# A change to a kernel

A Trainium2 kernel in raw Bass. Each change is traced through the code before it is run; then its result is given, and at the end why.

## The inputs

From the reference program:

~~~python
kernel_name = 'mk_cond_resid_d4_seqx_r8_055f47'
~~~

The reference program's inputs, by name, type and shape:

~~~text
x: float32 [8, 128, 512]
itok_B_2_6: int32 [8]
itok_B_1_7: int32 [8]
itok_B_0_23: int32 [8]
itok_Bx16_0_63: int32 [8, 16]
itok_B_207_1644: int32 [8]
L0_cond_W_gate: float32 [1376, 512]
L0_cond_W_up: float32 [1376, 512]
L0_cond_W_down: float32 [512, 1376]
L0_cond_A_gate: float32 [1, 16, 16, 512]
L0_cond_B_gate: float32 [1, 16, 1376, 16]
L0_cond_A_up: float32 [1, 16, 16, 512]
L0_cond_B_up: float32 [1, 16, 1376, 16]
L0_cond_A_down: float32 [1, 16, 16, 1376]
L0_cond_B_down: float32 [1, 16, 512, 16]
L1_cond_weight: float32 [512, 512]
L1_cond_bias: float32 [512]
L1_cond_lora_a_weights: float32 [8, 16, 512]
L1_cond_lora_b_weights: float32 [8, 512, 16]
L1_cond_scaling_factors: float32 [8]
L2_cond_W: float32 [512, 512]
L2_cond_b: float32 [512]
L2_cond_lora_As: float32 [32, 512, 16]
L2_cond_lora_Bs: float32 [32, 16, 512]
L3_cond_Wq: float32 [4096, 512]
L3_cond_Wk: float32 [1024, 512]
L3_cond_Wv: float32 [1024, 512]
L3_cond_Wo: float32 [512, 4096]
L3_cond_q_norm_w: float32 [128]
L3_cond_k_norm_w: float32 [128]
L3_cond_k_cache: float32 [64, 32, 8, 128]
L3_cond_v_cache: float32 [64, 32, 8, 128]
~~~

## The kernel

This version passes the check below. Parts that the changes do not touch are left out, as marked.

~~~python
from collections import namedtuple
from contextlib import ExitStack
import numpy as np
import concourse.bass as bass
from concourse import mybir
F32 = mybir.dt.float32
F32R = mybir.dt.float32r
I32 = mybir.dt.int32
F16 = mybir.dt.float16
ALU = mybir.AluOpType
ACT = mybir.ActivationFunctionType
AX = mybir.AxisListType
P = 128
B, S, H = 8, 128, 512
KT = H // P
R = 16
# ... lines 17 to 20 left out
BLK = 4
NT = B * S
TB = BLK * S
D, HQ, HK = 128, 32, 8
REP = HQ // HK
PAGES, PSIZE, NPP = 64, 32, 16
L = NPP * PSIZE
LT = L // P
NK = L + S
JT = NK // P
G = 2
NPAIR = HK // G
HP = G * REP
NH = HP + G
# ... lines 35 to 39 left out
FIRST = 1
ROUND = 1.5 * 2.0 ** 23
NRING = 8
BLOCK = 32
NCHUNK = 3 * KT + HP
PASSES = ((0, 0), (0, 1), (1, 0))
HALF = REP // 2
LIFT = 15.0 * float(np.log(2.0))
class Count:
    def __init__(self, sem, base=0):
        self.sem, self.base, self.n = sem, base, 0
# ... lines 51 to 53 left out
    def value(self, back=0):
        return self.base + (self.n - back)
def build_program(nc, a):
# ... lines 57 to 61 left out
    with ctx:
        def sem(name):
            return ctx.enter_context(nc.semaphore(name))
        def tensor(scope, name, shape, dt=F32):
            return scope.enter_context(nc.sbuf_tensor(name, shape, dt))
        bank = [ctx.enter_context(nc.psum_tensor(f"bank{i}", [P, 512], F32)) for i in range(2)]
        wide = [ctx.enter_context(nc.psum_tensor(f"wide{i}", [P, 1024], F32)) for i in range(2)]
        tail = [ctx.enter_context(nc.psum_tensor(f"tail{i}", [P, 512], F32)) for i in range(2)]
# ... lines 70 to 93 left out
        ss, var, rs, nt = (tensor(ctx, n, [P, NH]) for n in ("ss", "var", "rs", "nt"))
# ... lines 95 to 164 left out
        s_init = [sem(f"out_started{c}") for c in range(2)]
# ... lines 166 to 248 left out
        with nc.Block() as block:
            @block.sync
            def _(sp):
# ... lines 252 to 266 left out
                own = adapter_of(0, R)
# ... lines 268 to 287 left out
                own = adapter_of(1, 8)
# ... lines 289 to 294 left out
                own = adapter_of(2, 32)
# ... lines 296 to 343 left out
            def _(pool):
                prepare, low_weights, number_keys, split_keys, clear_bias, run_attention = attention.gpsimd(pool)
# ... lines 346 to 387 left out
                def rest_low(h):
# ... lines 389 to 392 left out
            def _(pe):
# ... lines 394 to 533 left out
                def fourth_quarter():
                    layer_quarter(5, 3, w2_hl, True).then_inc(s_grp, 1)
# ... lines 536 to 556 left out
            def _(act_e):
                ac = nc.scalar
# ... lines 559 to 723 left out
            def _(dve):
                step = Count(s_dve)
                v = nc.vector
                def then(ins):
                    step.inc(ins)
                    dve.wait_ge(s_dve, step.value())
# ... lines 730 to 792 left out
                def update(stage, bias, quarters=range(KT)):
                    c = stage % 2
                    for h in quarters:
                        dve.wait_ge(s_grp, stage * KT + h + 1)
                        if bias is None:
                            ins = v.tensor_tensor(xT[:, h, half(c)], quarter(stage, h), xT[:, h, half(c)], ALU.add)
                        else:
                            ins = v.scalar_tensor_tensor(xT[:, h, half(c)], quarter(stage, h), bias[:, h:h + 1], xT[:, h, half(c)], ALU.add, ALU.add)
# ... lines 801 to 840 left out
                angle, turned = trig_out[:, 0, :, :], trig_out[:, 1, :, :]
# ... lines 842 to 979 left out
def build_attention(nc, a, tensor, sem, bank, wide, tail, ident, seq_f, table, prime, ss, var, rs, nt, mx, nm, den, rden, rden_rows, q_scale,
                    tick, xT, xh, x_tok, rope_all, token_place, s_x1, s_xl, s_ropemade, s_ropest, s_xs, s_xlast, s_init, m_full, m_free, s_grp,
                    x_scratch, rope_scratch, share_scratch, out):
    def place(offset, name, shape, dt=F32):
        with ExitStack() as at:
            if offset:
                tensor(at, f"before_{name}", [P, offset // 4])
            return tensor(at, name, shape, dt)
    wkvT = place(0, "wkvT", [P, 2, KT, 2 * G * D], F32R)
    wqT = [place(o, f"wq{i}T", [P, 2, KT, REP * D], F32R) for i, o in enumerate((16384, 94208))]
    w_ring = [place(32768 + i * 2048 if i < 6 else 151552 + (i - 6) * 2048, f"w_ring{i}", [P, H]) for i in range(NRING)]
    prT = [place(o, f"prT{i}", [P, REP, JT, S], F32R) for i, o in enumerate((45056, 77824))]
    vt = [place(o, f"vt{i}", [P, JT, G * D], F32R) for i, o in enumerate((55296, 88064))]
    woT = [place(o, f"woT{i}", [P, HP, H], F32R) for i, o in enumerate((61440, 118784))]
    oT = place(110592, "oT", [P, G, 2, REP * S], F32R)
    pr = [place(135168 + h * 2560 if h < 6 else 163840 + (h - 6) * 2560, f"pr{h}", [P, NK]) for h in range(REP, HP)]
# ... lines 996 to 1009 stand in the diff
    rope = place(196608, "rope", [P, 4, D])
# ... lines 1011 to 1017 stand in the diff
    s_k = sem("cached_keys_loaded")
    s_v = sem("cached_values_loaded")
    s_carry = sem("pool_waits_carried")
# ... lines 1021 to 1023 left out
    s_step = sem("dve_step3")
    s_wl = [sem(f"weight_chunk_loaded{i}") for i in range(NRING)]
    s_whi = sem("weight_chunk_high_part_ready")
    s_wlo = sem("weight_chunk_low_part_ready")
    s_yfree = sem("last_share_stored")
    s_vnew = sem("new_values_copied")
    s_vhi = sem("values_high_part_ready")
# ... lines 1031 to 1038 stand in the diff
    s_nm = sem("negative_max_ready")
    s_exp = sem("exp_done")
    s_rden = sem("denominator_ready")
    s_den = sem("one_over_denominators_stored")
# ... lines 1043 to 1045 left out
    s_o = sem("values_copied")
    s_y = sem("out_share_full")
    s_yadd = sem("out_share_copied")
    s_out = sem("out_share_stored")
    s_last = sem("last_out_loaded")
    s_lastadd = sem("last_share_added")
    s_laststored = sem("last_out_stored")
    s_ohi = sem("values_high_part_copied")
# ... lines 1054 to 1056 left out
    s_rest = sem("probs_second_part_ready")
    s_turned = [[sem(f"probs_part{i}_turned{k}") for i in range(2)] for k in range(2)]
    s_th = [sem(f"turned_probs_high_part_ready{k}") for k in range(2)]
    s_tl = sem("turned_probs_low_part_ready")
    s_seen = sem("probs_seen_by_sync")
    c_full = [sem(f"chunk_full{i}") for i in range(2)]
    c_free = [sem(f"chunk_free{i}") for i in range(2)]
    FRONT, BACK = (3, 3), (1, 0)
    NHIGH = 3
    NSTEP = 16
    TURNED = 2
    TURN = [FRONT[i] + BACK[i] for i in range(2)]
# ... lines 1069 to 1074 left out
    def chunks_done(pair, count):
        return pair * NCHUNK + count
# ... lines 1077 to 1083 left out
    def late(extra, h):
        if extra == "next":
            return [h + 7] if 2 <= h < 5 else []
        return [h + 14] if extra == "out" and 2 <= h < 6 else []
    def chunk_pair(pair, extra):
        return pair + 1 if extra == "next" else pair
    k_pages = a["k_pages"]
    v_pages = a["v_pages"]
# ... lines 1092 to 1109 stand in the diff
    def gpsimd(pool):
        def load_x(b):
            nc.gpsimd.dma_start(xTb[:, :, :, :].rearrange("p i k c -> p (i k c)"),
                                x_scratch[bass.ds(b, 1)].rearrange("o p n -> (o p) n")).then_inc(s_xt, 16)
        def prepare():
            for i, primed in enumerate((s_vs, s_pv, s_carry, c_free[0], c_free[1], t_free[0], t_free[1],
                                        s_sfree, s_o, s_yadd, s_rope, s_klo)):
                nc.gpsimd.memset(prime[:, i:i + 1], 0.0).then_inc(primed, FIRST)
            nc.gpsimd.memset(prime[:, 17:18], 0.0).then_inc(s_sfull, HP)
# ... lines 1119 to 1124 left out
        def clear_bias():
            nc.gpsimd.memset(bias[:, L:NK], 0.0).then_inc(s_keyno, 1)
        CARRIES = 8
        NCARRY = CARRIES * B
        def carry(n):
            pool.wait_ge(s_carry, n + FIRST)
            nc.gpsimd.tensor_tensor(tick[:, 2:3], tick[:, 1:2], tick[:, 1:2], ALU.add).then_inc(s_carry, 1)
        def split_keys(u, n):
            pool.wait_ge(s_k, u * (16 * NPP) + 16 * NPP)
            pool.wait_ge(s_sfull, u * HP + HP)
            carry(n)
            cached = kT[:, :, 0:L].rearrange("p g (j s) -> p j g s", s=PSIZE)
            nc.gpsimd.tensor_copy(cached, k_raw[:, :, :, :]).then_inc(s_khi, 1)
            pool.wait_ge(s_khi, u + 1)
            nc.gpsimd.tensor_tensor(kT_low[:, :, 0:L].rearrange("p g (j s) -> p j g s", s=PSIZE), k_raw[:, :, :, :], cached,
                                    ALU.subtract).then_inc(s_klo, 1)
        def low_weights(pair, first, end):
            for i in range(first, end):
                pool.wait_ge(s_whi, chunks_done(pair, i + 1))
                nc.gpsimd.tensor_tensor(weight_place(i, 1), w_ring[i % NRING][:, :], weight_place(i, 0), ALU.subtract).then_inc(s_wlo, 1)
# ... lines 1145 to 1148 left out
        def add_share(u, b, n):
            pool.wait_ge(s_yadd, u + 1 + FIRST)
            carry(n)
            nc.gpsimd.dma_start(out[bass.ds(b, 1)].rearrange("o p h -> (o p) h"), y[:, :], accum_op=ALU.add).then_inc(s_out, 16)
        def split_values(u, n):
            pool.wait_ge(s_vnew, u + 1)
            pool.wait_ge(s_v, u * (16 * NPP) + 16 * NPP)
            pool.wait_ge(s_pv, u * G + FIRST)
            carry(n)
            nc.gpsimd.tensor_copy(vt[0][:, :, :], v_raw[:, :, :]).then_inc(s_vhi, 1)
            pool.wait_ge(s_vhi, u + 1)
            nc.gpsimd.tensor_tensor(vt[1][:, :, :], v_raw[:, :, :], vt[0][:, :, :], ALU.subtract).then_inc(s_vs, 1)
        def halve(u, n, k, first_turn):
            pool.wait_ge(s_exp, u * HP + HALF * (k + 1))
            carry(n)
            src, dst = (raw0, parts0) if first_turn else (raw, parts)
            nc.gpsimd.tensor_copy(dst[k][:, 0], src[:, k * HALF:(k + 1) * HALF, :]).then_inc(s_half, 1)
        def low_turned(u, n, k):
            pool.wait_ge(s_turned[k][1], u * 16 + 16)
            if k:
                pool.wait_ge(s_th[0], u + 1)
                pool.wait_ge(s_tl, u * 2 + 1)
            carry(n)
            nc.gpsimd.tensor_copy(prT[1][:, k * HALF:(k + 1) * HALF].rearrange("p h j q -> p (h j) q"), turned[k][1]).then_inc(s_tl, 1)
        def turn(pair, b, n, share, then_x, extra=None, rest_low=None, left=()):
# ... lines 1174 to 1239 stand in the diff
            turn(pair, B - 1, pair * NCARRY + (BEGUN + CARRIES * (B - 3)), B - 3, None)
            n = pair * NCARRY + (BEGUN + CARRIES * (B - 2) - 1)
            add_share(NPAIR * B - 2, B - 2, n)
            pool.wait_ge(s_out, 16 * (NPAIR * B - 1))
        return prepare, low_weights, number_keys, split_keys, clear_bias, run
    def sync(sp):
# ... lines 1246 to 1249 left out
        def load_keys(pair, b, pages):
            sp.wait_ge(s_klo, unit(pair, b) + FIRST)
            for j, page in enumerate(pages):
                sp.dma_start(k_raw[:, j, :, :].rearrange("p g s -> p (g s)"),
                             k_pages[bass.ds(page * NPAIR + pair, 1)].rearrange("o d n -> (o d) n")).then_inc(s_k, 16)
        def load_rope(pair, b):
            sp.wait_ge(s_rope, unit(pair, b) * G + FIRST)
            sp.dma_start(rope[:, :, :].rearrange("p i d -> p (i d)"),
                         rope_scratch[bass.ds(b, 1)].rearrange("o p n -> (o p) n")).then_inc(s_ropel, 16)
        def load_values(pair, b, pages):
            sp.wait_ge(s_vs, unit(pair, b) + FIRST)
            for j, page in enumerate(pages):
                i = j % (P // PSIZE)
                sp.dma_start(v_raw[i * PSIZE:(i + 1) * PSIZE, j // (P // PSIZE), :],
                             v_pages[bass.ds(page * NPAIR + pair, 1)].rearrange("o s n -> (o s) n")).then_inc(s_v, 16)
        def load_weights(pair, first, end):
            for i in range(first, end):
                if not isinstance(pair, int) or i >= NRING:
                    sp.wait_ge(s_wlo, room(pair, i))
                chunk = a["pair_weights"][pair * NCHUNK + i] if isinstance(pair, int) else a["pair_weights"][bass.ds(pair * NCHUNK + i, 1)].rearrange("o p n -> (o p) n")
# ... lines 1270 to 1277 stand in the diff
                        sp.wait_ge(s_half, u * 2 + k + 1)
                    sp.sem_inc(s_seen, 1)
                    sp.dma_start_transpose(turned[k][i], src[k][:, i].rearrange("p h n -> p (h n)")).then_inc(s_turned[k][i], 16)
        def load_unit(site, pair, b):
# ... lines 1282 to 1286 left out
        def run():
# ... lines 1288 to 1307 left out
            turn_probs(NPAIR * B - 1)
            sp.wait_ge(s_wlo, chunks_done(NPAIR, 0))
            sp.wait_ge(s_out, 16 * (NPAIR - 1) * B)
            sp.dma_start(w_ring[0][:, :], out[B - 1]).then_inc(s_last, 16)
            sp.wait_ge(s_lastadd, 1)
            sp.dma_start(out[B - 1], w_ring[1][:, :]).then_inc(s_laststored, 16)
# ... lines 1314 to 1328 stand in the diff
                for step in range(first, first + count):
                    k, (x_part, w_part) = step // 3, PASSES[step % 3]
                    if ready is not None and step % 3 == 0:
                        pe.wait_ge(s_wlo, ready + k + 1)
                    last = nc.tensor.matmul(bank[i][:, :], x[:, x_part, k, :], w[:, w_part, k, :],
                                            start=(step == 0), stop=(step == NPROD - 1))
# ... lines 1335 to 1345 left out
            def transposes(i, pieces):
                begin(i)
                for c, piece in enumerate(pieces):
                    last = nc.tensor.transpose(bank[i][:, c * P:(c + 1) * P], piece, ident[:, :])
                full[i].inc(last)
# ... lines 1351 to 1374 left out
            def score(h):
# ... lines 1376 to 1387 left out
                last.then_inc(s_sfull, 1)
# ... lines 1389 to 1391 left out
            elif front:
# ... lines 1393 to 1395 left out
                project(0, wkvT, ready=chunks_done(pair, 0))
                rest.to_tokens(2, 4)
                pe.wait_ge(s_x1, 4 * KT + 2)
                project(1, wqT[0], ready=chunks_done(pair, KT))
            if front:
                project(0, wqT[1], ready=chunks_done(pair, 2 * KT) if first_turn else None)
# ... lines 1402 to 1458 stand in the diff
                    for i in range(2):
                        pe.wait_ge(m_free[i], BLK // 2)
                    pe.wait_ge(s_x1, 5 * KT + 2)
                for h in range(HP):
                    if h == REP:
                        pe.wait_ge(c_free[1], rotated + FIRST)
# ... lines 1465 to 1471 left out
                        pe.wait_ge(m_free[i], B // 2)
        turns(pe, turn)
    def scalar(act):
        ac = nc.scalar
# ... lines 1476 to 1491 stand in the diff
                ac.copy(dst, src).then_inc(s_high, 1)
            def high_probs(w):
# ... lines 1494 to 1503 stand in the diff
                act.wait_ge(s_norm, u * G + g + 1)
                ac.copy(oT[:, g, 0, :], tail[g][:, :]).then_inc(s_ohi, 1)
            def probs(h):
                return pr[h - REP][:, :] if h >= REP else (raw if back else raw0)[:, h, :]
            def exponential(h):
                act.wait_ge(s_nm, n * HP + h + 1)
                scores = probs(h)
                ac.activation(scores, scores, ACT.Exp, bias=nm[:, h:h + 1], scale=q_scale[:, 0, head(h)],
                              accum_out=den[:, h:h + 1]).then_inc(s_exp, 1)
            def early(place):
                for i in EARLY[extra if back else None][place]:
                    if i == 0:
                        act.wait_ge(c_full[0], before[0] + 1)
                        act.wait_ge(c_full[1], before[1] + 1)
                    high_weights(chunk_pair(pair, extra), i)
            def store_shares():
                act.wait_ge(s_rden, u * 2 + 2)
                for i in range(P // BLOCK):
                    act.dma_start(share_scratch[:, i * BLOCK:(i + 1) * BLOCK], rden_rows[i * BLOCK:i * BLOCK + HP, :]).then_inc(s_den, 16)
            def spread_shares():
                act.wait_ge(s_den, u * (16 * P // BLOCK) + 16 * P // BLOCK)
                act.wait_ge(s_turned[0][1], u * 16 + 16)
                act.dma_start(spread[:, :, :].rearrange("p g n -> p (g n)"),
                              share_scratch.rearrange("(o h) p -> o (h p)", o=1).to_broadcast([P, HP * P])).then_inc(s_spread, 16)
            def new_keys_values(n):
                arrive()
# ... lines 1530 to 1536 stand in the diff
                full0.n += 1
            elif front:
                new_keys_values(n)
                rest.token(2)
# ... lines 1541 to 1585 stand in the diff
                    for i in late(extra, h):
                        high_weights(chunk_pair(pair, extra), i)
                    exponential(h)
                    if not back and h in (1, 3):
                        rest.token(h + 3)
# ... lines 1591 to 1598 stand in the diff
        def first_rope():
            ac.copy(rope[:, :, :], rope_all[:, 0].rearrange("p i j d -> p (i j) d")).then_inc(s_ropel, 16)
        def run(rest):
            turns(act, lambda *args: turn(*args, rest))
        return high_weights, first_rope, run
# ... lines 1604 to 1610 stand in the diff
            def then(ins):
                at.inc(ins)
                dve.wait_ge(s_step, at.value())
            def arrive():
                full1.n += 1
                dve.wait_ge(c_full[1], full1.value())
            def root_begin():
                dve.wait_ge(c_free[0], before[0] + 2 + FIRST)
                then(v.tensor_scalar(var[:, :], ss[:, :], 1.0 / D, EPS, ALU.mult, ALU.add))
                then(v.tensor_scalar(rs[:, :].bitcast(I32), var[:, :].bitcast(I32), -0.5, float(0x5F3759DF), ALU.mult, ALU.add))
            def newton():
                x_, y_, t_ = var[:, :], rs[:, :], nt[:, :]
                then(v.tensor_tensor(t_, y_, y_, ALU.mult))
                then(v.scalar_tensor_tensor(t_, t_, -0.5, x_, ALU.mult, ALU.mult))
                then(v.scalar_tensor_tensor(y_, t_, 1.5, y_, ALU.add, ALU.mult))
# ... lines 1626 to 1642 stand in the diff
                v.tensor_tensor(low, wide[w][:, :].rearrange("p (j h q) -> p j h q", j=2, h=REP), high_part, ALU.subtract).then_inc(t_free[w], 1)
            def low_new():
                dve.wait_ge(s_phi, u * 3 + 3)
                v.tensor_tensor(prT[1][:, :, JT - 1, :], bank[0][:, :].rearrange("p (h q) -> p h q", h=REP), prT[0][:, :, JT - 1, :],
                                ALU.subtract).then_inc(c_free[0], 1)
            def rest_of(h):
                dve.wait_ge(s_half, n * 2 + h // HALF + 1)
# ... lines 1650 to 1661 stand in the diff
                dve.wait_ge(s_high, n * NHIGH + nth)
                v.tensor_tensor(dst, src, high_part, ALU.subtract).then_inc(c_free[i], 1)
            def mask_max(h):
                dve.wait_ge(s_sfull, n * HP + h + 1 + HP)
                v.memset(tick[:, 0:1], 0.0)
                scores = wide[h % 2][:, :].rearrange("p (c k) -> p c k", c=2)[:, :, 0:NK // 2]
# ... lines 1668 to 1670 left out
                dve.wait_ge(s_sfree, n * HP + h + 1 + FIRST)
                v.tensor_scalar(nm[:, h:h + 1], mx[:, h:h + 1], q_scale[:, 1, head(h)], LIFT, ALU.mult, ALU.add).then_inc(s_nm, 1)
            def mask_keys():
                then(v.tensor_scalar(bias[:, 0:L], key_no[:, :], seq_f[:, bass.ds(b, 1)], NEG, ALU.is_ge, ALU.mult))
            def shares():
                dve.wait_ge(s_exp, u * HP + HP)
                v.reciprocal(rden[:, 0:HP], den[:, :]).then_inc(s_rden, 1)
                dve.wait_ge(s_rden, u * 2 + 1)
                v.transpose(rden_rows[:, :], rden[:, :]).then_inc(s_rden, 1)
            def normalise(g):
                dve.wait_ge(s_pv, u * G + g + 1 + FIRST)
                dve.wait_ge(s_spread, u * 16 + 16)
                v.tensor_tensor(tail[g][:, :], tail[g][:, :], spread[:, g, :], ALU.mult).then_inc(s_norm, 1)
# ... lines 1684 to 1737 stand in the diff
                    rest.update(3)
                mask_keys()
                if back:
# ... lines 1741 to 1758 stand in the diff
    return Attention(sync, gpsimd, tensor_engine, scalar, vector)
_NAMES = ["itok_B_2_6", "itok_B_1_7", "itok_B_0_23", "itok_Bx16_0_63", "itok_B_207_1644",
          "L1_cond_bias", "L1_cond_scaling_factors", "L2_cond_b",
# ... lines 1762 to 1782 left out
    both = np.stack([features(get(f"L0_cond_{n}")[0].transpose(0, 2, 1)).reshape(-1, FT, P) for n in ("B_gate", "B_up")], axis=2)
    for i, (first, end) in enumerate(B_TILES):
# ... lines 1785 to 1791 left out
    for pair in range(NPAIR):
# ... lines 1793 to 1809 left out
~~~

## The check

Each version is built for the chip and then run in the instruction-level simulator with its race detector on. The run must end, and the outputs must be finite and agree with the reference within bounds. A version can fail by a data race, a semaphore race, a deadlock, NaN or inf, wrong values, a read of memory that it has not written, or a refusal by the build. The simulator fills memory that was never written with NaN and refuses most reads of bytes that still belong to an earlier tile. The race detector takes semaphore waits and drains, with what follows from them, as order. Queue order serves between TensorE's matmuls and transposes, except in the row-tile case below; on another engine it does not order a compute instruction's write after an earlier compute instruction's read, whatever the distance. It also counts as data races, when nothing orders them, two engines on one PSUM bank and 32-partition quadrant, reads included; two matmuls from different row tiles of one tiling mode into one bank and quadrant; and two Pool instructions in which different Q7 cores both read or both write the same 16 partitions, the cores being counted from each operand's start partition. A wait on an engine's compute instruction covers its earlier compute instructions. Most reads of SBUF or PSUM bytes last written under another tensor's name are refused, padding included.

## Change 1, to the kernel above

~~~diff
--- before.py
+++ after.py
@@ -996,14 +996,16 @@
     raw0, raw = (place(o, n, [P, REP, NK]) for n, o in (("first_raw", 135168), ("raw", 45056)))
     parts0, parts = ([place(o + i * 5120, f"{n}{i}", [P, 2, HALF, NK], F16) for i in range(2)] for n, o in (("first_parts", 45056), ("parts", 135168)))
     turned0 = place(82944, "turned0", [P, 2, HALF * JT, S], F16)
-    turned = [[turned0[:, 0], turned0[:, 1]], [place(o, f"turned1_{i}", [P, HALF * JT, S], F16)[:, :, :] for i, o in enumerate((114688, 187392))]]
+    turned = [[turned0[:, 0], turned0[:, 1]], [place(o, f"turned1_{i}", [P, HALF * JT, S], F16)[:, :, :] for i, o in enumerate((183296, 205824))]]
     spread = place(135168, "spread", [P, G, REP * S])
     k_raw = place(155648, "k_raw", [P, NPP, G, PSIZE])
     xTb = place(159744, "xTb", [P, 2, KT, S], F32R)
     bias = place(168960, "bias", [P, NK])
     kT = place(172032, "kT", [P, G, NK], F32R)
     kT_low = place(177152, "kT_low", [P, G, NK], F32R)
-    qk = place(182272, "qk", [P, NH, D])
+    qk = place(182272, "qk", [P, G, D])
+    qT_low = place(183296, "qT_low", [P, G, REP * S], F32R)
+    first_squares = place(110592, "first_squares", [P, 2, REP * D])
     rb = place(187392, "rb", [P, REP + G, D])
     key_no = place(190464, "key_no", [P, L], mybir.dt.int16)
     ra = place(191488, "ra", [P, NH, D])
@@ -1011,7 +1013,6 @@
     y = place(198656, "y", [P, H])
     v_raw = place(200704, "v_raw", [P, JT, G * D])
     qT = place(205824, "qT", [P, G, REP * S], F32R)
-    qT_low = oT[:, 0, :, :]
     s_xt = sem("xTb_loaded")
     s_ropel = sem("rope_loaded")
     s_high = sem("keys_and_queries_high_part_ready")
@@ -1031,8 +1032,7 @@
     s_vs = sem("values_split")
     s_phi = sem("probs_high_part_ready")
     s_kc = sem("new_keys_copied")
-    s_q0 = sem("first_queries_copied")
-    s_q1 = sem("second_queries_copied")
+    s_q1 = sem("second_queries_squared")
     s_rope = sem("rotated")
     s_sfull = sem("scores_full")
     s_sfree = sem("scores_masked")
@@ -1092,18 +1092,19 @@
     def unit(pair, b):
         return pair * B + b
     def turns(eng, turn):
-        turn(0, 0, [0, 0], True, False, "out", False, True)
-        for pair in range(NPAIR - 1):
-            with eng.Fori(0, B - 2) as last:
-                turn(pair, last + 1, [pair * (B * TURN[i]) + last * TURN[i] + FRONT[i] for i in range(2)], True, True, None, True, True)
-            turn(pair, B - 1, [pair * (B * TURN[i]) + ((B - 2) * TURN[i] + FRONT[i]) for i in range(2)], True, True, "next", True, True)
-            turn(pair + 1, 0, [pair * (B * TURN[i]) + ((B - 1) * TURN[i] + FRONT[i]) for i in range(2)], True, True, "out", True, True)
-        pair = NPAIR - 1
-        done = [pair * B * TURN[i] + FRONT[i] for i in range(2)]
-        with eng.Fori(0, B - 2) as last:
-            turn(pair, last + 1, [last * TURN[i] + done[i] for i in range(2)], True, True, None, True, True)
-        turn(pair, B - 1, [(B - 2) * TURN[i] + done[i] for i in range(2)], True, True, None, True, False)
-        turn(NPAIR, 0, [(B - 1) * TURN[i] + done[i] for i in range(2)], False, True, None, False, False)
+        def before(n):
+            return [n * TURN[i] + FRONT[i] - TURN[i] for i in range(2)]
+        turn(0, 0, [0, 0], True, False, False, "out", False, True)
+        turn(0, 1, before(1), True, True, False, None, True, True)
+        for pair in range(NPAIR):
+            if pair:
+                turn(pair, 0, before(pair * B), True, True, True, None, True, True)
+                turn(pair, 1, before(pair * B + 1), True, True, True, "out", True, True)
+            with eng.Fori(0, B - 3) as last:
+                turn(pair, last + 2, before(last + (pair * B + 2)), True, True, True, None, True, True)
+            more = pair + 1 < NPAIR
+            turn(pair, B - 1, before(pair * B + B - 1), True, True, True, "next" if more else None, True, more)
+        turn(NPAIR, 0, before(NPAIR * B), False, True, True, None, False, False)
     def head(h):
         i = h if h < REP else h + G
         return slice(i, i + 1)
@@ -1174,66 +1175,65 @@
             u = unit(pair, b)
             own = chunk_pair(pair, extra)
             first_turn = extra and share is None
-            if not first_turn:
-                split_keys(u, n)
-            if share is not None:
-                add_share(u - 2, share, n + 1)
-                n = n + 1
             if then_x is not None:
                 pool.wait_ge(s_q1, u + 1)
-                carry(n + 1)
+                carry(n)
                 if first_turn:
                     pool.wait_ge(s_xs[0], 16 * BLK)
                 load_x(then_x)
                 n = n + 1
+            if extra == "next":
+                low_weights(own, 0, KT)
+            if share is not None:
+                add_share(u - 2, share, n)
+                n = n + 1
+            if not first_turn:
+                pool.wait_ge(s_rope, u * G + G + FIRST)
+                split_keys(u, n)
+                n = n + 1
             if left:
-                pool.wait_ge(s_step, u * NSTEP + TURNED)
                 low_weights(0, *left)
             if first_turn:
                 pool.wait_ge(s_grp, 6 * KT)
                 clear_bias()
             share_room(u, share is not None)
-            first = 0
             if extra == "next":
-                pool.wait_ge(s_step, u * NSTEP + TURNED)
-                low_weights(own, 0, KT)
-                first = KT
-            if extra == "out":
-                first = 3 * KT
-            if first_turn:
+                low_weights(own, KT, 2 * KT)
+            elif first_turn:
                 rest_low(2)
                 rest_low(3)
                 pool.wait_ge(s_init[0], 16 * BLK)
-            if not first_turn:
-                split_values(u, n + 1)
-            if extra:
                 pool.wait_ge(s_step, u * NSTEP + MASKED)
-                low_weights(own, first, first + KT)
-            if first_turn:
+                low_weights(own, 3 * KT, 4 * KT)
                 for i in range(2):
                     pool.wait_ge(m_full[i], B // 2)
                 pool.wait_ge(s_xlast, 16 * (B // 4))
-                split_values(u, n + 1)
+            elif extra == "out":
+                low_weights(own, 3 * KT, 4 * KT)
+            split_values(u, n)
             for k in range(2):
-                halve(u, n + 2 + k, k, first_turn)
-            if extra:
-                if first_turn:
-                    pool.wait_ge(s_init[1], 16 * BLK)
-                low_weights(own, first + KT, LEFT[0] if first_turn else first + 2 * KT)
+                halve(u, n + 1 + k, k, first_turn)
+            if extra == "next":
+                low_weights(own, 2 * KT, 3 * KT)
+            elif first_turn:
+                pool.wait_ge(s_init[1], 16 * BLK)
+                low_weights(own, 4 * KT, LEFT[0])
+            elif extra == "out":
+                low_weights(own, 4 * KT, NCHUNK)
             for k in range(2):
-                low_turned(u, n + 4 + k, k)
+                low_turned(u, n + 3 + k, k)
         LEFT = (NCHUNK - 2, NCHUNK)
         MASKED = NSTEP
         def run(rest_low):
-            turn(0, 0, 0, None, 1, "out", rest_low)
+            turn(0, 0, 1, None, 1, "out", rest_low)
             turn(0, 1, 7, None, 2, left=LEFT)
             BEGUN = 14
             with pool.Fori(0, NPAIR - 1) as pair:
                 with pool.Fori(0, B - 3) as b:
                     turn(pair, b + 2, pair * NCARRY + b * CARRIES + BEGUN, b, b + 3)
                 turn(pair, B - 1, pair * NCARRY + (BEGUN + CARRIES * (B - 3)), B - 3, 0, "next")
-                turn(pair + 1, 0, pair * NCARRY + (BEGUN + CARRIES * (B - 2)), B - 2, 1, "out")
-                turn(pair + 1, 1, pair * NCARRY + (BEGUN + CARRIES * (B - 1)), B - 1, 2)
+                turn(pair + 1, 0, pair * NCARRY + (BEGUN + CARRIES * (B - 2)), B - 2, 1)
+                turn(pair + 1, 1, pair * NCARRY + (BEGUN + CARRIES * (B - 1)), B - 1, 2, "out")
             pair = NPAIR - 1
             with pool.Fori(0, B - 3) as b:
                 turn(pair, b + 2, b * CARRIES + (pair * NCARRY + BEGUN), b, b + 3)
@@ -1270,8 +1270,11 @@
                 sp.dma_start(w_ring[i % NRING][:, :], chunk).then_inc(s_wl[i % NRING], 16)
         def turn_probs(u, first_turn=False):
             src = parts0 if first_turn else parts
-            for i in range(2):
-                for k in range(2):
+            for k in range(2):
+                if k:
+                    sp.wait_ge(s_sfull, u * HP + 2 * HP)
+                    sp.sem_inc(s_seen, 1)
+                for i in range(2):
                     if i:
                         sp.wait_ge(s_rest, u * REP + HALF * (k + 1))
                     else:
@@ -1314,15 +1317,14 @@
             sp.wait_ge(s_laststored, 16)
         return pages_of, load_keys, load_rope, load_values, load_weights, turn_probs, run
     def tensor_engine(pe, rest):
-        def turn(pair, b, before, front, back, extra, projected, ahead):
-            n, u = unit(pair, b), unit(pair, b - 1)
+        def turn(pair, b, before, front, back, share, extra, projected, ahead):
+            n, u, w = unit(pair, b), unit(pair, b - 1), unit(pair, b - 2)
             full = [Count(c, before[i]) for i, c in enumerate(c_full)]
             def begin(i):
                 pe.wait_ge(c_free[i], full[i].value() + FIRST)
             first_turn = isinstance(b, int) and b == 0
             NPROD = KT * len(PASSES)
-            AHEAD = [h for h in range(REP)] + [REP + 5 * h for h in range(REP + 1)]
-            assert AHEAD[HP] == 2 * NPROD
+            AHEAD = [0] + [1 + 3 * h for h in range(HP - 1)] + [2 * NPROD]
             def project(i, w, first=0, count=NPROD, ready=None, x=xTb if back else xh[:, 0]):
                 if first == 0:
                     begin(i)
@@ -1402,57 +1404,59 @@
             if not back:
                 rest.third_quarter()
                 rest.fourth_rows()
+            def output(place, of, h0, m):
+                g = h0 // REP
+                if g:
+                    pe.wait_ge(s_ohi, of * G + g + 1)
+                else:
+                    pe.wait_ge(s_o, of * G + 1 + FIRST)
+                for o_part, w_parts in ((0, (0, 1)), (1, (0,))):
+                    if g and o_part:
+                        pe.wait_ge(s_o, of * G + g + 1 + FIRST)
+                    for h in range(h0, h0 + m):
+                        for w_part in w_parts:
+                            last = nc.tensor.matmul(place[:, :], oT[:, g, o_part, (h % REP) * S:(h % REP + 1) * S], woT[w_part][:, h, :],
+                                                    start=(h == o_part == w_part == 0), stop=(h == HP - 1 and o_part == 1))
+                return last
+            if share:
+                pe.wait_ge(s_wlo, chunks_done(pair, 0) if isinstance(b, int) and b < 2 else chunks_done(pair, NCHUNK))
+                output(tail[1], w, 0, REP)
+                output(tail[1], w, REP, REP).then_inc(s_y, 1)
             if back:
-                pe.wait_ge(s_yadd, u + FIRST)
-                pe.wait_ge(s_vs, u + 1 + FIRST)
                 for k in range(2):
                     pe.wait_ge(s_th[k], u + 1)
+                pe.wait_ge(s_tl, u * 2 + 2)
+            if front:
+                pe.wait_ge(s_step, n * NSTEP + TURNED)
+                transposes(1, [ra[:, i, :] for i in range(REP)])
+            if back:
+                pe.wait_ge(s_vs, u + 1 + FIRST)
+                pe.wait_ge(s_o, u * G + FIRST)
                 sums(0, range(JT), (0, 1), 0)
-                pe.wait_ge(s_tl, u * 2 + 2)
+            if front:
+                if not back:
+                    rest.fourth_quarter()
+                pe.wait_ge(s_rope, n * G + 2 + FIRST)
+                transposes(0, [ra[:, REP + i, :] for i in range(G)])
+            if back:
                 sums(0, (0, 1), (0,), 1)
                 probs_wide(1, 0)
+            if front:
+                transposes(1, [ra[:, REP + G + i, :] for i in range(REP)])
+                rotated = full[1].value()
+            if back:
                 sums(0, (2, 3), (0,), 1)
                 probs_wide(1, 1)
                 sums(0, (JT - 1,), (0,), 1).then_inc(s_pv, 1)
                 transposes(0, probs_of(1, JT - 1))
-            if back:
-                pe.wait_ge(s_o, u * G + FIRST)
+                pe.wait_ge(s_yadd, u + FIRST)
                 values(1, 0)
                 values(1, 1)
                 values_new(1)
-            def output(h0, m):
-                g = h0 // REP
-                if g:
-                    pe.wait_ge(s_ohi, u * G + g + 1)
-                else:
-                    pe.wait_ge(s_o, u * G + 1 + FIRST)
-                for o_part, w_parts in ((0, (0, 1)), (1, (0,))):
-                    if g and o_part:
-                        pe.wait_ge(s_o, u * G + g + 1 + FIRST)
-                    for h in range(h0, h0 + m):
-                        for w_part in w_parts:
-                            last = nc.tensor.matmul(tail[0][:, :], oT[:, g, o_part, (h % REP) * S:(h % REP + 1) * S], woT[w_part][:, h, :],
-                                                    start=(h == o_part == w_part == 0), stop=(h == HP - 1 and o_part == 1))
-                return last
-            if back:
-                pe.wait_ge(s_wlo, chunks_done(pair, 0) if first_turn else chunks_done(pair, NCHUNK))
-                output(0, REP)
+            if back and not front:
+                output(tail[0], u, 0, REP)
+                output(tail[0], u, REP, REP).then_inc(s_y, 1)
             if front:
-                pe.wait_ge(s_step, n * NSTEP + TURNED)
-                transposes(1, [ra[:, i, :] for i in range(REP)])
-            if back:
-                output(REP, REP // 2)
-            if front:
-                if not back:
-                    rest.fourth_quarter()
-                pe.wait_ge(s_rope, n * G + (1 if back else 2) + FIRST)
-                transposes(0, [ra[:, REP + i, :] for i in range(G)])
-            if back:
-                output(REP + REP // 2, REP // 2).then_inc(s_y, 1)
-            if front:
-                pe.wait_ge(s_rope, n * G + 2 + FIRST)
-                transposes(1, [ra[:, REP + G + i, :] for i in range(REP)])
-                rotated = full[1].value()
                 begin(0)
                 pe.wait_ge(s_klo, n + 1 + FIRST)
                 if not back:
@@ -1476,16 +1480,22 @@
         def high_weights(pair, i):
             act.wait_ge(s_wl[i % NRING], loaded(pair, i))
             ac.copy(weight_place(i, 0), w_ring[i % NRING][:, :]).then_inc(s_whi, 1)
-        def turn(pair, b, before, front, back, extra, projected, ahead, rest):
-            n, u = unit(pair, b), unit(pair, b - 1)
+        def turn(pair, b, before, front, back, share, extra, projected, ahead, rest):
+            n, u, w = unit(pair, b), unit(pair, b - 1), unit(pair, b - 2)
             full0 = Count(c_full[0], before[0])
             def arrive():
                 full0.n += 1
                 act.wait_ge(c_full[0], full0.value())
-            def squares(i, h0, m):
+            def squares(i, h0, m, first=None):
                 for h in range(m):
                     head = bank[i][:, h * D:(h + 1) * D]
-                    last = ac.activation(head, head, ACT.Square, accum_out=ss[:, h0 + h:h0 + h + 1])
+                    if m == G:
+                        to = head
+                    else:
+                        to = (wide[0][:, i * H:(i + 1) * H] if back else first_squares[:, i, :])[:, h * D:(h + 1) * D]
+                    last = ac.activation(to, head, ACT.Square, accum_out=ss[:, h0 + h:h0 + h + 1])
+                    if h == 0 and first:
+                        last.then_inc(first, 1)
                 last.then_inc(c_free[i], 1)
             def high(bank_no, nth, dst, src):
                 act.wait_ge(c_full[bank_no], before[bank_no] + nth)
@@ -1494,10 +1504,10 @@
                 act.wait_ge(t_full[w], u + 1)
                 ac.copy(prT[0][:, :, 2 * w:2 * w + 2, :].rearrange("p h j q -> p j h q"),
                         wide[w][:, :].rearrange("p (j h q) -> p j h q", j=2, h=REP)).then_inc(s_phi, 1)
-            def high_turned(k):
-                act.wait_ge(s_turned[k][0], n * 16 + 16)
-                act.wait_ge(s_rest, n * REP + HALF * (k + 1))
-                if not back:
+            def high_turned(of, k, swapped):
+                act.wait_ge(s_turned[k][0], of * 16 + 16)
+                act.wait_ge(s_rest, of * REP + HALF * (k + 1))
+                if swapped:
                     act.wait_ge(s_turned[k][1], 16)
                 ac.copy(prT[0][:, k * HALF:(k + 1) * HALF].rearrange("p h j q -> p (h j) q"), turned[k][0]).then_inc(s_th[k], 1)
             def copy_values(g):
@@ -1530,7 +1540,7 @@
                 act.wait_ge(s_vs, n + FIRST)
                 ac.copy(v_raw[:, LT, :], bank[0][:, G * D:2 * G * D]).then_inc(s_vnew, 1)
                 act.wait_ge(s_rope, n * G + FIRST)
-                ac.copy(qk[:, REP:REP + G, :], bank[0][:, 0:G * D].rearrange("p (h d) -> p h d", d=D)).then_inc(s_kc, 1)
+                ac.copy(qk[:, :, :], bank[0][:, 0:G * D].rearrange("p (h d) -> p h d", d=D)).then_inc(s_kc, 1)
                 act.wait_ge(s_kc, n + 1)
                 squares(0, REP, G)
             if projected:
@@ -1541,45 +1551,44 @@
             if back:
                 store_shares()
             if front:
-                act.wait_ge(s_q0, n + 1)
+                act.wait_ge(c_full[1], before[1] + 1)
                 squares(1, 0, REP)
             if back:
                 spread_shares()
             if front:
                 early(0)
                 arrive()
-                ac.copy(qk[:, REP + G:NH, :], bank[0][:, :].rearrange("p (h d) -> p h d", d=D)).then_inc(s_q1, 1)
-                act.wait_ge(s_q1, n + 1)
-                squares(0, REP + G, REP)
+                squares(0, REP + G, REP, s_q1)
                 if not back:
                     act.wait_ge(s_xs[0], 16 * BLK)
                     for i in range(3 * KT, 4 * KT):
                         high_weights(pair, i)
             if back:
-                early(1)
+                high_turned(u, 1, not share)
+            early(1)
+            if share:
+                act.wait_ge(s_yfree, n)
+                act.wait_ge(s_y, w + 1)
+                ac.copy(y[:, :], tail[1][:, :]).then_inc(s_yadd, 1)
+            early(2)
+            if front:
+                high(1, 2, qT[:, 0, :], bank[1][:, :])
+                early(3)
+                high(0, 3, kT[:, :, L:NK], bank[0][:, 0:G * S].rearrange("p (g c) -> p g c", g=G))
+            early(4)
+            if back:
                 high_probs(0)
-                early(2)
+            early(5)
+            if front:
+                high(1, 3, qT[:, 1, :], bank[1][:, :])
+            early(6)
+            if back:
                 high_probs(1)
-                arrive()
+                act.wait_ge(c_full[0], before[0] + (4 if front else 1))
                 ac.copy(prT[0][:, :, JT - 1, :], bank[0][:, :].rearrange("p (h q) -> p h q", h=REP)).then_inc(s_phi, 1)
                 copy_values(0)
-            own = BACK[0] if back else 0
-            if back:
                 copy_values(1)
-            early(3)
-            if front:
-                high(1, 2, qT[:, 0, :], bank[1][:, :])
-                early(4)
-                high(0, 3 + own, kT[:, :, L:NK], bank[0][:, 0:G * S].rearrange("p (g c) -> p g c", g=G))
-                early(5)
-                high(1, 3, qT[:, 1, :], bank[1][:, :])
-                early(6)
-            if back:
-                if front:
-                    act.wait_ge(s_yfree, n + 1)
-                    act.wait_ge(s_y, u + 1)
-                    ac.copy(y[:, :], tail[0][:, :]).then_inc(s_yadd, 1)
-            if not back:
+            else:
                 rest.updated()
             if front:
                 for h in range(HP):
@@ -1591,8 +1600,7 @@
                     if ahead and h == (REP + 1 if back else HP - 1):
                         full0.n = (TURN if back else FRONT)[0]
                         new_keys_values(n + 1)
-                    if h == (REP + 1 if back else HP - 1):
-                        high_turned(0)
+                high_turned(n, 0, not back)
             if not back:
                 act.wait_ge(s_xlast, 16 * (B // 4))
                 act.wait_ge(s_xs[1], 16 * (BLK - 2))
@@ -1604,7 +1612,7 @@
     def vector(dve, rest):
         v = nc.vector
         half = D // 2
-        def turn(pair, b, before, front, back, extra, projected, ahead):
+        def turn(pair, b, before, front, back, share, extra, projected, ahead):
             n, u = unit(pair, b), unit(pair, b - 1)
             full1 = Count(c_full[1], before[1])
             at = Count(s_step, n * NSTEP)
@@ -1626,17 +1634,16 @@
             def scales():
                 v.tensor_scalar(q_scale[:, 0, :], rs[:, :], SCALE, None, ALU.mult)
                 then(v.tensor_scalar(q_scale[:, 1, :], rs[:, :], -SCALE, None, ALU.mult))
-            def rotate(h0, m0, kinds, between=None):
-                for k0, m, kind in kinds:
-                    q, o, s = qk[:, k0:k0 + m, :], ra[:, k0:k0 + m, :], rb[:, k0 - h0:k0 - h0 + m, :]
+            def rotate(h0, m0, kinds):
+                for k0, m, kind, q in kinds:
+                    o, s = ra[:, k0:k0 + m, :], rb[:, k0 - h0:k0 - h0 + m, :]
                     cos_w, sin_w = (rope[:, 2 * kind + i:2 * kind + i + 1, :] for i in range(2))
                     v.tensor_tensor(o, q, cos_w.to_broadcast([P, m, D]), ALU.mult)
-                    if between:
-                        between()
                     v.tensor_tensor(s[:, :, 0:half], q[:, :, half:D], sin_w[:, :, 0:half].to_broadcast([P, m, half]), ALU.mult)
                     last = v.tensor_tensor(s[:, :, half:D], q[:, :, 0:half], sin_w[:, :, half:D].to_broadcast([P, m, half]), ALU.mult)
                 then(last)
                 return v.tensor_tensor(ra[:, h0:h0 + m0, :], ra[:, h0:h0 + m0, :], rb[:, 0:m0, :], ALU.add)
+            first_q, second_q = (bank[i][:, :].rearrange("p (h d) -> p h d", d=D) for i in (1, 0))
             def low_probs(w):
                 dve.wait_ge(s_phi, u * 3 + w + 1)
                 low, high_part = (t[:, :, 2 * w:2 * w + 2, :].rearrange("p h j q -> p j h q") for t in (prT[1], prT[0]))
@@ -1650,12 +1657,6 @@
                 src, dst = (raw, parts) if back else (raw0, parts0)
                 first, second = (dst[h // HALF][:, i, h % HALF, :] for i in range(2))
                 v.tensor_tensor(second, src[:, h, :], first, ALU.subtract).then_inc(s_rest, 1)
-            def high_turned(k):
-                dve.wait_ge(s_turned[k][0], n * 16 + 16)
-                dve.wait_ge(s_rest, n * REP + HALF * (k + 1))
-                if not back:
-                    dve.wait_ge(s_turned[k][1], 16)
-                v.tensor_copy(prT[0][:, k * HALF:(k + 1) * HALF].rearrange("p h j q -> p (h j) q"), turned[k][0]).then_inc(s_th[k], 1)
             def halves(t):
                 return t.rearrange("p (c k) -> p c k", c=2)
             def low(nth, i, dst, src, high_part):
@@ -1684,54 +1685,28 @@
             def low_values(g):
                 dve.wait_ge(s_ohi, u * G + g + 1)
                 v.tensor_tensor(oT[:, g, 1, :], tail[g][:, :], oT[:, g, 0, :], ALU.subtract).then_inc(s_o, 1)
-            if front:
-                arrive()
-                v.tensor_copy(qk[:, 0:REP, :], bank[1][:, :].rearrange("p (h d) -> p h d", d=D)).then_inc(s_q0, 1)
             if back:
                 shares()
             if front:
+                arrive()
                 dve.wait_ge(s_ropel, n * 16 + 16)
                 dve.wait_ge(s_kc, n + 1)
-                dve.wait_ge(s_q0, n + 1)
-                if back:
-                    dve.wait_ge(s_tl, u * 2 + 2)
-                then(rotate(0, REP + G, ((0, REP, 0), (REP, G, 1))))
+                then(rotate(0, REP + G, ((0, REP, 0, first_q), (REP, G, 1, qk[:, :, :]))))
             if not back:
-                dve.wait_ge(s_q1, n + 1)
-                rotate(REP + G, REP, ((REP + G, REP, 0),)).then_inc(s_rope, 1)
-            if back:
-                low_probs(0)
-            if front and extra != "next":
+                dve.wait_ge(c_full[0], before[0] + 2)
+                rotate(REP + G, REP, ((REP + G, REP, 0, second_q),)).then_inc(s_rope, 1)
+            if front:
                 root_begin()
-            if back:
-                low_probs(1)
-                normalise(0)
-                low_new()
-                low_values(0)
-            if front:
-                if extra == "next":
-                    root_begin()
-                newton()
-            if back:
-                normalise(1)
-            if front:
-                newton()
-            if back:
-                low_values(1)
-                if not front:
-                    dve.wait_ge(s_last, 16)
-                    dve.wait_ge(s_y, u + 1)
-                    v.tensor_tensor(w_ring[1][:, :], tail[0][:, :], w_ring[0][:, :], ALU.add).then_inc(s_lastadd, 1)
-            if front:
-                newton()
+                for _ in range(3):
+                    newton()
                 keys = ra[:, REP:REP + G, :]
                 v.tensor_tensor(keys, keys, rs[:, REP:REP + G].rearrange("p (h o) -> p h o", o=1).to_broadcast([P, G, D]), ALU.mult).then_inc(s_rope, 1)
                 if back:
-                    rotate(REP + G, REP, ((REP + G, REP, 0),),
-                           lambda: low(1, 1, qT_low[:, 0, :], bank[1][:, :], qT[:, 0, :])).then_inc(s_rope, 1)
+                    rotate(REP + G, REP, ((REP + G, REP, 0, second_q),)).then_inc(s_rope, 1)
                 else:
                     scales()
-                    low(1, 1, qT_low[:, 0, :], bank[1][:, :], qT[:, 0, :])
+                low(1, 1, qT_low[:, 0, :], bank[1][:, :], qT[:, 0, :])
+                if not back:
                     rest.update(2)
                 low(2, 0, kT_low[:, :, L:NK], bank[0][:, 0:G * S].rearrange("p (g c) -> p g c", g=G), kT[:, :, L:NK])
                 if not back:
@@ -1741,18 +1716,33 @@
                     scales()
                 else:
                     dve.wait_ge(s_keyno, 4)
+            if back:
+                low_probs(0)
+            if front:
                 low(3, 1, qT_low[:, 1, :], bank[1][:, :], qT[:, 1, :])
+            if back:
+                low_probs(1)
+                normalise(0)
+                low_new()
+                low_values(0)
+                normalise(1)
+                if not front:
+                    low_values(1)
+                    dve.wait_ge(s_last, 16)
+                    dve.wait_ge(s_y, u + 1)
+                    v.tensor_tensor(w_ring[1][:, :], tail[0][:, :], w_ring[0][:, :], ALU.add).then_inc(s_lastadd, 1)
             if front:
                 for h in range(HP):
                     mask_max(h)
+                    if back and h == 0:
+                        low_values(1)
                     if not back and h < 2:
                         rest.low_x(h)
                     if not back and h in (2, 4):
                         rest.token(h + 3)
-                    if h in (REP - 1, REP + 1):
+                    if h in (REP + 1, HP - 1):
                         for i in range(HALF):
-                            rest_of((h - REP + 1) // 2 * HALF + i)
-                high_turned(1)
+                            rest_of((h - REP - 1) // 2 * HALF + i)
                 assert at.n == NSTEP, at.n
         dve.wait_ge(s_keyno, 3)
         turns(dve, turn)
~~~

### Trace

1. Diff in order.
 - Layout: `turned[1]` moves to 183296 and 205824. `qk` shrinks to `[P, G, D]`. `qT_low` gets its own place at 183296. `first_squares` is new at 110592.
 - Semaphores: `s_q0` goes, and `s_q1` now means squared.
 - `turns`: turns 0 and 1 of each pair are unrolled, the loop is shorter, and a `share` flag is added.
 - Pool `turn`: `load_x`, `add_share`, `split_keys` and the weights are reordered, with new carry numbers.
 - Sync `turn_probs`: order becomes k outer, with a wait on `s_sfull` for k=1.
 - TensorE: the output share moves one turn later, into `tail[1]`, and transposes interleave with the sums.
 - ScalarE: the query `squares` write to `wide[0]` or `first_squares`. Both `high_turned` calls are here. `y` is copied from `tail[1]`.
 - VectorE: the copies of bank 1 disappear, `rotate` reads `bank[1]` and `bank[0]`, and the low parts and root are reordered.

2. Places in SBUF. `qk` takes 2*128*4 = 1024 bytes, 182272 to 183296. `qT_low` takes 2*512*4 = 4096, up to 187392, where `rb` begins. `turned1_0` takes 2*5*128*2 = 2560, 183296 to 185856, over `qT_low`. `turned1_1` covers 205824 to 208384, over `qT`. `first_squares` covers 110592 to 114688, over `oT[:, 0]`.

3. Can the DMA into `turned[1]` overwrite query parts still being read? Sync waits `sp.wait_ge(s_sfull, u * HP + 2 * HP)` for k=1. The prime gives 8 and each unit adds 8, so u=0 needs 16, which is all eight scores of unit 0; u=5 needs 56. TensorE has then finished with `qT` and `qT_low`.

4. Can the next unit's queries overwrite `turned[1]` before it is read? ScalarE issues `high_turned(u, 1, not share)` before `high(1, 2, qT[:, 0, :], ...)`, and VectorE's `low(1, ...)` waits on `s_high` from that later ScalarE instruction, so `turned1_0` has been read. For `turned1_1`, Pool's `low_turned` raises `s_tl`. TensorE has `pe.wait_ge(s_tl, u * 2 + 2)` ahead of `transposes(1, ...)`, and `high(1, 2, ...)` waits for that transpose on `c_full[1]`. Both overlaps close.

5. `squares` into `wide[0]`: does it meet scores or probabilities there? ScalarE has passed `exponential(7)` of the previous turn, whose `s_nm` wait covers `mask_max(6)`, the last reader of `wide[0]`. TensorE's next printed write, `probs_wide(1, 0)`, follows `pe.wait_ge(s_rope, n * G + 2 + FIRST)`. VectorE raises that after `root_begin`, which waits `c_free[0]` at `before[0] + 2 + FIRST`, raised by the second `squares`. A wait on it covers the earlier ScalarE compute instructions, so `wide[0]` is handed over in order. The body of `probs_wide` is left out; its name and its `t_full`/`t_free` partners point to `wide`.

6. Now `bank[1]`, the first queries. In the old code VectorE copied the bank, raised `s_q0`, and ScalarE began with `act.wait_ge(s_q0, n + 1)`. That ordered the two engines on one bank. The new ScalarE lines are `act.wait_ge(c_full[1], before[1] + 1)` and `squares(1, 0, REP)`, which reads `bank[1][:, h * D:(h + 1) * D]` on all 128 partitions. The new VectorE lines are `arrive()`, the waits on `s_ropel` and `s_kc`, then `rotate(0, REP + G, ((0, REP, 0, first_q), ...))`, where `first_q` is a view of `bank[1]`. Its first instruction multiplies `q` by `cos_w`, and two more read the halves.
 Is there an order between them?

7. Take a middle turn, pair 0, b=3, n=3, where TURN is [4, 3]. `before(3)` gives 3*3 + 3 - 3 = 9 for each of index 0 (3*4+3-4 = 11) and index 1 (9). Thus both engines wait for `c_full[1]` at 10, the one projection into bank 1.
 VectorE's other waits:
 - `s_ropel` at 64 comes from the rope DMA, which waits on `s_rope` of the earlier turn. It says nothing of these squares.
 - `s_kc` at 4 is raised by ScalarE's copy into `qk` inside `new_keys_values`, called ahead in the previous turn. That is before `squares(1, 0, REP)`, so it does not cover it.
 - `shares()` waits `s_exp`, again earlier on ScalarE.
 In the other direction, ScalarE's `store_shares` waits `s_rden` at `u * 2 + 2`, from `shares()`, which VectorE issues before `rotate`. It does not cover `rotate` either. The two streams are therefore free to read `bank[1]` at the same time.

8. Could `c_free[1]` or a TensorE wait close it? `squares` raises `c_free[1]`, but VectorE does not wait on it here; `root_begin` waits `c_free[0]`, and only after `rotate`. TensorE's wait on `s_step` at TURNED protects its own next transposes, not these reads. Nothing separates the two readers.
 Does reading alone matter? The Trainium skill's page "PSUM — Partial Sum Buffer" lists ScalarE reads against VectorE reads on one bank and quadrant among the collisions, with mostly wrong data returned, and the check counts reads too. The squares no longer write `bank[1]`, which takes away the write hazard but leaves this one.

9. The first turn, n=0. VectorE waits `c_full[1]` at 1, `s_kc` at 1 and `s_ropel`. ScalarE raises `s_kc`, then does `squares(0, REP, G)`, the left-out `rest.token(2)`, and `squares(1, 0, REP)`. The same pair is open as far as the printed lines show. It repeats on bank 0: VectorE waits only `c_full[0]` at `before[0] + 2` and rotates `second_q`, while ScalarE's `squares(0, REP + G, REP, s_q1)` starts after the same count. With `back`, bank 0 is ordered, because `rotate` of `second_q` follows `root_begin` and its `c_free[0]` wait.

10. The rest, briefly. `share` is false for turns 0 and 1, so `w` begins at unit 0 when n=2. `tail[1]` for the share starts after ScalarE and VectorE finished values of group 1, since `output` waits `s_o` at `of * G + 2 + FIRST` before its last part and `s_ohi` for the group. For its first matmul into `tail[1]`, `output` itself waits only on `s_o` at `of * G + 1 + FIRST`; but the previous turn's scores already come before it on TensorE, and the waits inside `score` are left out, so that ordering is not decided here. Pool carry numbers in the steady turn are n for `load_x`, n+1, n+2, then n+3 for `split_values`, n+4 and n+5, n+6 and n+7: eight, equal to CARRIES. Turn 1 at 7 uses seven, 7 to 13, and BEGUN is 14. Turn 0 passes 1: `load_x` takes 1, then 2, 3, 4, 5, 6; whether 0 is taken lies in left-out code.

11. Weighing. Step 7 is on every steady turn and depends on no left-out line of those functions; step 9 adds the first turn. No certain deadlock or refusal was found ahead of it. The forecast is a PSUM bank conflict between ScalarE's squares and VectorE's rotation, reported as a data race.

Verdict before the run: it fails with a data race (chance of passing: 8 in 100).

### Result

The version failed with a data race.

~~~text
PsumBankConflict: PSUM bank conflict (core 0): DVE READ(bank1) and the earlier Activation READ(bank1) both use PSUM bank 1, partitions 0-31, and nothing orders them: the earlier instruction is Activation instruction #192 and engine DVE is only synchronized with Activation instructions through #185.
Prior Instruction I-8445 : ACT Activation out=[dt.float32@first_squares_set+896:[[1024, 128], [1, 128]], dt.float32@ss_set+3:[[10, 128], [1, 1]]] in=[dt.float32@bank1_set+384:[[512, 128], [1, 128]], 0, 1, 0] func=ActivationFunctionType.Square  update:S[chunk_free1]++1
Current Instruction I-10414 : DVE TensorTensor wait:S[new_keys_copied]>=1 out=[dt.float32@ra_set:[[1280, 128], [1, 512]]] in=[dt.float32@bank1_set:[[512, 128], [1, 512]], dt.float32@rope_set:[[512, 128], [0, 4], [1, 128]]] op=AluOpType.mult 
~~~

## Trying a fix

Step 7's missing order on bank1, shown in step 9's first turn: Activation #192 (I-8445) is the fourth square, column 384; I-10414 is `rotate`'s first multiply, after `new_keys_copied` at 1. DVE knows Activation only through #185. Step 9's bank 0 twin is mended too.

~~~diff
--- before.py
+++ after.py
@@ -1690,9 +1690,10 @@
             if front:
                 arrive()
+                dve.wait_ge(c_free[1], before[1] + 1 + FIRST)
                 dve.wait_ge(s_ropel, n * 16 + 16)
                 dve.wait_ge(s_kc, n + 1)
                 then(rotate(0, REP + G, ((0, REP, 0, first_q), (REP, G, 1, qk[:, :, :]))))
             if not back:
-                dve.wait_ge(c_full[0], before[0] + 2)
+                dve.wait_ge(c_free[0], before[0] + 2 + FIRST)
                 rotate(REP + G, REP, ((REP + G, REP, 0, second_q),)).then_inc(s_rope, 1)
             if front:
~~~

Each rotation now follows the last square of its bank; TensorE's waits on `s_step` and `s_rope` still hold the bank until the rotation ends. `c_free[1]` gains three a turn, so its first is `before[1] + 1 + FIRST`; later ones follow this wait. ScalarE needs only `shares()` from VectorE beforehand, so no cycle appears in printed lines. The main risk is a second fault in the reordered turns, in scratch or probabilities, that this race hid. Chance of passing: 77 in 100.

The patched version passed the check.

The pass bears out that the reported pair on bank 1 was the fault, and shows that, apart from the bank 0 pair that the same patch orders, no fault hid behind it in the simulator; the patched version was not run on a chip. Both waits order real reads, so the patch cures it. It gives up overlap of rotation and squares. The `c_free[0]` hunk was not tested alone. The forecast's "only `shares()`" is false: `new_keys_values` also waits on `s_rope`, raised by VectorE a turn earlier.

## Why change 1 failed

The deciding rule stands in the message and in the Trainium skill's page "PSUM — Partial Sum Buffer": two engines on one bank and quadrant collide, reads against reads included. That page measures ScalarE reads against VectorE reads raising the error on trn2, mostly with wrong data, so overlapping reads would harm a chip run. Before the change, VectorE read the first queries from bank 1 once, for its copy into `qk`, and `s_q0` held ScalarE's squares back until that copy was done.

The trace in hindsight. The forecast was right. Steps 6 to 9 decided it; the reported pair is the first-turn case of step 9, and the steady-turn case of step 7 does not appear in the message.

Step 7 is false in "9 for each of index 0": `before(3)` gives 11 for index 0 and 9 for index 1; the wait of 10 is right. Step 10 is false in "starts after ScalarE and VectorE finished values of group 1, since": the wait at `of * G + 2 + FIRST` stands before the last matmuls, not before the first write to `tail[1]`. The step then admits that doubt, resting on left-out lines; the patched version's simulator pass met no such race.

To carry over. When a change lets a second engine read a PSUM bank directly instead of an SBUF copy, check that semaphore waits, directly or through a chain, order that read against the other engine's reads and writes of the same bank and 32-partition quadrant; a shared wait on the producer's count does not.
